# A change to a kernel

A Trainium2 kernel in raw Bass. Each change is traced through the code before it is run; then its result is given, and at the end why.

## The inputs

From the reference program:

~~~python
kernel_name = 'mk_decoder_preln_d1_seqx_r8_6795c0'
~~~

The reference program's inputs, by name, type and shape:

~~~text
x: float32 [128, 64, 128]
ctx_1024: float32 [128, 64, 128]
mask_BxS2_if1: int32 [128, 64]
L0_attn_Wq: float32 [128, 128]
L0_attn_Wk: float32 [128, 128]
L0_attn_Wv: float32 [128, 128]
L0_attn_Wo: float32 [128, 128]
L0_ffn_ln_scale: float32 [128]
L0_ffn_ln_bias: float32 [128]
L0_ffn_gate_w: float32 [8, 128]
L0_ffn_Wg: float32 [8, 128, 256]
L0_ffn_Wu: float32 [8, 128, 256]
L0_ffn_Wd: float32 [8, 256, 128]
L0_ffn_sWg: float32 [128, 256]
L0_ffn_sWu: float32 [128, 256]
L0_ffn_sWd: float32 [256, 128]
~~~

## The kernel

This version passes the check below. Parts that the changes do not touch are left out, as marked.

~~~python
import numpy as np
import concourse.bass as bass
from concourse import mybir
# ... lines 4 to 9 stand in the diff
AX = mybir.AxisListType.X
P = 128
SEQS, T, D = 128, 64, 128
TOKENS = SEQS * T
H, DH = 16, 8
HALF = DH // 2
TILES = TOKENS // P
GT = 4
GROUPS = TILES // GT
GS = GT * P // T
GN = GT * P
R, C = 8, 2
E9 = DH + 1
SHARED_FROM = GROUPS + 2
BEHIND = 4
RING = 4
E, INTER, TOP = 8, 256, 2
CH = INTER // P
LN_EPS, DEN_EPS, TOP_EPS = 1e-5, 1e-6, 1e-5
SCALE = DH ** -0.5
MASKED = -1e9 / SCALE
REGION = TOKENS + P
TILE_MAX = (TOP * TOKENS + E * (P - 1)) // P
SPARE = TILE_MAX - TOP * TOKENS // P
ROW = D + 2
NOWHERE = 1 << 20
UNROLL = 15
TURNS = TILE_MAX // UNROLL
LAG = 3
TILE_BITS = 7
C_STEPS = 21
X_FIRST = 4 * GT
B_LOADS = 4
SET_ZERO, SET_DVE = 9, 7
Y_RING = 4
CONST = {"ident": P, "causal": T, "cos": HALF, "sin": HALF, "row": R, "half": C, "order": E, "before": P,
         "region": E, "place": GT * TOP, "upto": E * E, "tile": TILE_MAX}
CONST_AT = dict(zip(CONST, np.cumsum([0, *CONST.values()])[:-1].tolist()))
CONST_N = sum(CONST.values())
def shape_constants():
    c = np.zeros((P, CONST_N), np.float32)
    def part(name):
        return c[:, CONST_AT[name]:CONST_AT[name] + CONST[name]]
    p = np.arange(P)
    part("ident")[:] = np.eye(P)
    part("causal")[:] = (p % T)[:, None] <= np.arange(T)[None, :]
    inv = np.float32(10000.0) ** (-np.arange(HALF, dtype=np.float32) / np.float32(HALF))
    ang = (p % T).astype(np.float32)[:, None] * inv[None, :].astype(np.float32)
    part("cos")[:] = np.cos(ang)
    part("sin")[:] = np.sin(ang)
    part("row")[:] = (p // DH % R)[:, None] == np.arange(R)[None, :]
    part("half")[:] = (p // T)[:, None] == np.arange(C)[None, :]
    part("order")[:] = np.arange(E, 0, -1)[None, :]
    part("before")[:] = p[:, None] < p[None, :]
    part("region")[:] = np.arange(E)[None, :] * REGION
    n = np.arange(GT * TOP)
    part("place")[:] = p[:, None] + (n // TOP * P + n % TOP * TOKENS)[None, :]
    part("upto")[:] = np.tril(np.ones((E, E))).reshape(1, -1)
    part("tile")[:] = np.arange(TILE_MAX)[None, :]
    return c
def on(g):
    return not isinstance(g, int) or 0 <= g < GROUPS
def since(g, first):
    return not isinstance(g, int) or g >= first
def decoder_block(nc, x, ctx, mask, wq, wk, wv, wo, ln_scale, ln_bias, gate_w, wg, wu, wd, swg, swu, swd,
                  consts, out):
    routed = nc.dram_tensor("routed", [E * REGION + SPARE * P, ROW], F32, kind="Internal").ap()
# ... lines 77 to 83 stand in the diff
        F_UP, F_HT, F_X, F_O = (0, 1, 2), (3, 4, 5), 6, 7
        X = sb("X", [P, TILES, D])
        xfT = sb("xfT", [P, TOKENS])
        con = sb("con", [P, CONST_N])
        wqkvT = sb("wqkvT", [P, 3 * D])
        woT = sb("woT", [P, D])
        gateT = sb("gateT", [P, E])
        gate_sum = sb("gate_sum", [P, E])
        lnp = sb("lnp", [P, 2])
        shared_up_w = sb("shared_up_w", [P, 2, INTER])
        shared_down_w = sb("shared_down_w", [P, CH, D])
        ones_row = sb("ones_row", [1, P], BF16)
        before = sb("before", [P, P], BF16)
        ones = sb("ones", [P, P], BF16)
        minus_half = sb("minus_half", [P, GT])
        epsilon = sb("epsilon", [P, GT])
        def const(name):
            return con[:, CONST_AT[name]:CONST_AT[name] + CONST[name]]
        ident, causal, cos, sin, row, halves, order = (
            const(n) for n in ("ident", "causal", "cos", "sin", "row", "half", "order"))
        a_stat = sb("a_stat", [P, GT, 6])
        a_mv = sb("a_mv", [P, GT, 2])
        a_rs = sb("a_rs", [P, GT])
        a_nm = sb("a_nm", [P, GT])
        a_xn = sb("a_xn", [P, GT, D])
        a_xnT = sb("a_xnT", [P, GN])
        qk = sb("qk", [P, GT * 2 * D])
        rot = sb("rot", [P, GT * 2 * D])
        phi = sb("phi", [P, GT * 2 * D])
        qT = sb("qT", [P, 2, GN])
        KQ = sb("KQ", [P, 2, 2, GS, C, T])
        Kc, Qc = KQ[:, 0], KQ[:, 1]
        Vblk = sb("Vblk", [P, 2, GS, R, C, E9])
        Qblk = sb("Qblk", [P, RING, R, T])
        Am = sb("Am", [P, 2, R * T])
        a_den = sb("a_den", [P, 2, R * C])
        a_rec = sb("a_rec", [P, 2, R * C])
        a_y = sb("a_y", [P, GT, D])
        a_yT = sb("a_yT", [P, GN])
        b_stat = sb("b_stat", [P, GT, 6])
        b_mv = sb("b_mv", [P, GT, 2])
# ... lines 125 to 129 left out
        maskB = sb("maskB", [P, GN], I32)
        ctxT = sb("ctxT", [P, 2, GN])
        bias_row = sb("bias_row", [1, 2, GN], BF16)
        Kblk = sb("Kblk", [P, RING, R, T])
        Cblk = sb("Cblk", [P, 2, GS, R // 2, C, 2, E9])
        mx = sb("mx", [P, GS, R])
        shift = sb("shift", [P, GS, R])
        Ex = sb("Ex", [P, 2, R * T])
        ExT = sb("ExT", [P, 2, R // 2, C, T])
        b_rec = sb("b_rec", [P, 2, R * C])
        b_y = sb("b_y", [P, 2, D])
        c_stat = sb("c_stat", [P, GT, 6])
        c_mv = sb("c_mv", [P, GT, 2])
        c_rs = sb("c_rs", [P, GT])
        c_nm = sb("c_nm", [P, GT])
        c_rs2 = sb("c_rs2", [P, GT])
        c_row = sb("c_row", [P, 2, GT, TOP, ROW])
        c_xfT = sb("c_xfT", [P, GN])
        c_p = sb("c_p", [P, GT, E])
        c_t = sb("c_t", [P, GT, E])
        c_pick = sb("c_pick", [P, TOP, GT, E])
        c_sel = sb("c_sel", [P, GT, E], BF16)
        c_m = sb("c_m", [P, GT])
        c_best = sb("c_best", [P, TOP, GT])
        c_pos = sb("c_pos", [P, GT, E])
        c_hit = sb("c_hit", [P, TOP, GT, E])
        c_at = sb("c_at", [P, GT, TOP])
        c_idx = sb("c_idx", [P, 2, GT, TOP], I32)
        c_place = sb("c_place", [P, GT, TOP])
        c_base = sb("c_base", [P, E])
        pad = sb("pad", [P, ROW])
        tick = sb("tick", [P, 2])
        t_cnt = sb("t_cnt", [1, E])
        t_int = sb("t_int", [1, E], I32)
        t_nt = sb("t_nt", [1, E])
        t_sq = sb("t_sq", [1, E, E])
        t_end = sb("t_end", [1, E])
        t_ge = Kblk[0:1, :, :, :].rearrange("p m r n -> p (m r n)")[:, 0:TILE_MAX * E].rearrange("p (n e) -> p n e", e=E)
        t_e = sb("t_e", [1, TILE_MAX])
        t_st = sb("t_st", [1, TILE_MAX])
        t_pad = sb("t_pad", [1, E], I32)
        t_expert = sb("t_expert", [1, TILE_MAX], I32)
        t_row = sb("t_row", [1, TILE_MAX], I32)
        wup = KQ[:, :, :, :, :, :].rearrange("p a m b c n -> p (a m b c n)").rearrange("p (e m i) -> p e m i", e=E, m=2)
        wdn = Qblk[:, :, :, :].rearrange("p m r n -> p (m r n)").rearrange("p (e c d) -> p e c d", e=E, c=CH)
# ... lines 175 to 182 stand in the diff
        y_in = Cblk[:, :, :, :, :, :, :].rearrange("p m b r c q e -> p (m b r c q e)")
        y_in2 = Kblk[:, :, :, :].rearrange("p m r n -> p (m r n)")
        names = """w_in x_in0 x_in1 x_in2 con_in s_in ffw_in set_z set_ps set_cp set_ps2 set_d
            a_st a_ag a_ve a_pw a_rsd a_xnd a_xnT_ps a_xnTd a_qk_ps a_qkd a_v_ps a_vd a_r2 a_r1 a_rt a_mn a_ex a_ph
            a_qT_ps a_qTd a_kT_ps a_kcd a_qb a_s a_am a_av a_dn a_rc a_yd a_yT_ps a_yTd a_o a_x1
            b_st b_ag b_ve b_pw b_rsd b_xnd b_qT_ps b_qcd b_in b_cT_ps b_cTd b_bi b_kb b_cb b_s b_mx b_mh
            b_e b_eT_ps b_eTd b_av b_rc b_yd b_x2
            c_st c_ag c_ve c_pw c_rsd c_xf c_cp c_v1 c_v2 c_ve2 c_rsd2 c_xfT_ps c_xfTd c_lg_ps c_ch c_lg c_ex c_seld
# ... lines 191 to 197 stand in the diff
        f_in = [S[f"f_in{u}"] for u in range(UNROLL)]
        f_out = [S[f"f_out{u}"] for u in range(UNROLL)]
        y_ld = [S[f"y_ld{u}"] for u in range(Y_RING)]
        block = stack.enter_context(nc.Block())
        tok = x.rearrange("(t s) k d -> (s k) t d", s=2)
        tok_out = out.rearrange("(t s) k d -> (s k) t d", s=2)
        ctx_v = ctx.rearrange("b k d -> k b d")
        ctx_p = ctx.rearrange("(t s) k d -> (s k) t d", s=2)
        mixed_v = mixed.rearrange("(o t p) d -> o p t d", o=TOP, p=P)
        def group(i):
            return bass.ds(i * GT, GT)
        def steps(eng, step):
            first, last = BEHIND + 2, GROUPS - BEHIND
            for s in range(-3, first):
                step(s, s % 2)
            with eng.Fori(first, last - 1, 2) as s:
                step(s, 0)
                step(s + 1, 1)
            for s in range(last, GROUPS + BEHIND + 1):
                step(s, s % 2)
        def slot_of(g, k):
            return (g, k) if 0 <= k < GS else (g - 1, k + GS) if k < 0 else (g + 1, k - GS)
        def s_is_last(s):
            return isinstance(s, int) and s == GROUPS + BEHIND - 1
        def shared_of(s, k):
            return (s - SHARED_FROM) * GS + k if isinstance(s, int) else -1
        def routed_slots(eng, slot):
            for u in range(UNROLL):
                slot(0, u)
            with eng.Fori(1, TURNS) as t:
                for u in range(UNROLL):
                    slot(t, u)
            for u in range(LAG):
                slot(TURNS, u)
        def tile_of(t, u, back):
            t, u = (t, u - back) if u >= back else (t - 1, u - back + UNROLL)
            return None if isinstance(t, int) and not 0 <= t < TURNS else (t, u)
        def is_first(t, u):
            return isinstance(t, int) and t == 0 and u == 0
        @block.sync
        def _(sp):
            sp.dma_start(con[:, :], consts).then_inc(S["con_in"], 16)
            for n, w in enumerate((wq, wk, wv, wo)):
# ... lines 241 to 246 left out
            def load_ctx(j):
                sp.dma_start(ctxP[:, :, :], ctx_p[:, group(j), :]).then_inc(S["b_in"], 16)
                for half in range(2):
                    sp.dma_start(ctxD[half * T:(half + 1) * T, :, :],
                                 ctx_v[:, bass.ds(j * GS, GS), :]).then_inc(S["b_in"], 16)
                sp.dma_start(maskB[:, :], mask[bass.ds(j * GS, GS), :].rearrange("b k -> (b k)")
                             .rearrange("(o n) -> o n", o=1).to_broadcast([P, GN])).then_inc(S["b_in"], 16)
            load_ctx(0)
            sp.dma_start(X[:, X_FIRST:TILES, :], tok[:, X_FIRST:TILES, :]).then_inc(S["x_in2"], 16)
            for n, w in enumerate((swg, swu)):
                sp.dma_start(shared_up_w[:, n, :], w).then_inc(S["s_in"], 16)
            sp.dma_start(shared_down_w[:, :, :], swd.rearrange("(c i) d -> i c d", c=CH)).then_inc(S["s_in"], 16)
# ... lines 259 to 272 left out
            for n, w in enumerate((wg, wu)):
                sp.dma_start(wup[:, :, n, :], w.rearrange("e d i -> d e i")).then_inc(S["ffw_in"], 16)
            for c in range(CH):
                sp.dma_start(wdn[:, :, c, :],
                             wd[:, c * P:(c + 1) * P, :].rearrange("e i d -> i e d")).then_inc(S["ffw_in"], 16)
            sp.wait_ge(S["t_done"], 1)
            for e in range(E):
                at = sp.value_load(t_pad[0:1, e:e + 1], min_val=e * REGION, max_val=e * REGION + TOKENS)
                sp.dma_start(routed[bass.ds(at, P), :], pad[:, :]).then_inc(S["t_padded"], 16)
# ... lines 282 to 285 left out
            def load_tile(t, u):
                at = sp.value_load(t_row[0:1, bass.ds(t * UNROLL + u, 1)], min_val=0,
                                   max_val=E * REGION + (SPARE - 1) * P)
                if since(t, 1):
                    sp.wait_ge(f_out[u], 16 * t)
                sp.dma_start(f_x[:, u, :], routed[bass.ds(at, P), :]).then_inc(f_in[u], 16)
            for u in range(UNROLL):
                load_tile(0, u)
            with sp.Fori(1, TURNS) as t:
                for u in range(UNROLL):
                    load_tile(t, u)
            for u in range(UNROLL):
                sp.wait_ge(f_out[u], 16 * TURNS)
            def load_mixed(i, u):
                sp.dma_start(y_in[:, u * GN:(u + 1) * GN].rearrange("p (t d) -> p t d", t=GT),
                             mixed_v[0][:, group(i), :]).then_inc(y_ld[u], 16)
                sp.dma_start(y_in2[:, u * GN:(u + 1) * GN].rearrange("p (t d) -> p t d", t=GT),
# ... lines 303 to 310 left out
        def _(pe):
# ... lines 312 to 320 left out
            def a_norm_T(f, d):
# ... lines 322 to 324 left out
                elif since(f, 1):
# ... lines 326 to 329 left out
            def a_project(f, h):
# ... lines 331 to 335 left out
                for m, bank in enumerate((FRONT1, FRONT0)):
# ... lines 337 to 349 left out
            def a_q_T(f, h, c):
# ... lines 351 to 357 left out
                v = phi[:, :].rearrange("p (t a d) -> p t a d", t=GT, a=2)
# ... lines 359 to 361 left out
            def a_k_T(f, h, d):
# ... lines 363 to 366 left out
                v = phi[:, :].rearrange("p (t a d) -> p t a d", t=GT, a=2)
# ... lines 368 to 378 left out
            def a_values_wait(a, k):
# ... lines 380 to 382 left out
                elif k == 0:
                    if not since(a, 1):
                        pe.wait_ge(S["set_cp"], 3)
                    pe.wait_ge(S["a_vd"], C * a + C)
                    if since(a, 1):
# ... lines 388 to 440 left out
            def b_probs_T(b, k):
                pe.wait_ge(S["b_e"], GS * b + k + 1)
                if since(b, 1) or k >= 1:
                    pe.wait_ge(S["b_eTd"], GS * b + k)
                for rp in range(R // 2):
                    ins = pe.transpose(banks[B_T][:, rp * P:(rp + 1) * P], Ex[:, k % 2, rp * P:(rp + 1) * P], ident)
                ins.then_inc(S["b_eT_ps"], 1)
            def b_values_wait(b, k):
# ... lines 449 to 451 left out
                elif k == 0:
                    pe.wait_ge(S["b_cb"], 4 * b + 4)
                    if since(b, 1):
# ... lines 455 to 493 left out
            def s_up(i):
# ... lines 495 to 498 left out
                for c in range(CH):
                    if i:
                        pe.wait_ge(S["s_hd"], CH * i + c - 1)
                    for m in range(2):
                        ins = pe.matmul(banks[S_UP[c][m]][:, :], shared_up_w[:, m, c * P:(c + 1) * P],
                                        xfT[:, i * GN:(i + 1) * GN], start=True, stop=True)
                    ins.then_inc(S["s_up"], 1)
            def s_down(i):
                pe.wait_ge(S["s_hd"], CH * i + CH)
# ... lines 508 to 511 left out
                for t in range(GT):
                    for c in range(CH):
                        ins = pe.matmul(banks[S_O[i % 2]][:, t * D:(t + 1) * D], s_h[:, i % 2, c, t * P:(t + 1) * P],
                                        shared_down_w[:, c, :], start=(c == 0), stop=(c == CH - 1))
                ins.then_inc(S["s_dn"], 1)
            def step(s, par):
                f, a, h, b, c, d = s + 1, s, s - 1, s - 2, s - 3, s - BEHIND
                odd = 1 - par
                for k in range(GS):
# ... lines 521 to 529 left out
                        a_out_T(h, f, d)
                    if k == 3 and on(h):
                        a_out(h, f)
                    if k == 4 and on(c):
                        c_norm_T(c, h, odd)
                    if k == 5 and on(f):
                        a_q_T(f, h, c)
                    if k == 7 and on(h):
                        b_norm_T(h, f)
                    if on(b):
                        b_scores(b, k, par)
                    last_b, n = slot_of(b, k - 1)
                    if on(last_b):
                        b_probs_T(last_b, n)
                    next_a, m = slot_of(a, k + 1)
                    if on(next_a):
                        a_scores(next_a, m, odd if m == 0 else par)
                    if on(a):
                        a_values_wait(a, k)
                    if on(last_b):
                        b_values_wait(last_b, n)
                    for r in range(R):
                        if on(a):
                            ins_a = a_values(k, par, r)
                        if on(last_b):
                            ins_b = b_values(n, par if k else odd, r)
                    if on(a):
                        ins_a.then_inc(S["a_av"], 1)
                    if on(last_b):
                        ins_b.then_inc(S["b_av"], 1)
                    if k == 4 and on(d):
                        c_positions(d, h)
                    if k == 5 and on(f):
                        a_k_T(f, h, d)
                    if k == 6 and on(c):
                        c_logits(c, f, d)
                    i = shared_of(s, k)
                    if i in range(GROUPS):
                        s_up(i)
                    if i in range(1, GROUPS + 1):
                        s_down(i - 1)
# ... lines 571 to 590 stand in the diff
                    ins = pe.transpose(banks[F_HT[u % 3]][:, c * P:(c + 1) * P],
                                       f_h[:, u % 3, c * P:(c + 1) * P], ident)
                ins.then_inc(S["f_hT_ps"], 1)
            def tile_down(t, u, e):
                n = t * UNROLL + u
                pe.wait_ge(S["f_hTd"], n + 1)
                if not is_first(t, u):
                    pe.wait_ge(S["f_yd"], n)
                for c in range(CH):
                    ins = pe.matmul(banks[F_O][:, 0:D], f_hT[:, u % 3, c * P:(c + 1) * P],
                                    wdn[:, bass.ds(e, 1), c, :].rearrange("p o d -> p (o d)"),
                                    start=(c == 0), stop=(c == CH - 1))
                ins.then_inc(S["f_dn"], 1)
            def slot(t, u):
# ... lines 605 to 615 stand in the diff
                    tile_down(*third, experts[u - LAG])
                if tile_of(t, u, 2):
                    hidden_T(*tile_of(t, u, 2))
            experts = {}
            routed_slots(pe, slot)
        @block.scalar
        def _(act):
            act.wait_ge(S["set_ps"], 1)
            act.copy(wqkvT[:, :], banks[0][:, 0:3 * D]).then_inc(S["set_cp"], 1)
            act.copy(woT[:, :], banks[0][:, 3 * D:4 * D]).then_inc(S["set_cp"], 1)
            act.wait_ge(S["set_ps2"], 1)
            act.copy(gate_sum[:, :], banks[1][:, E:2 * E]).then_inc(S["set_cp"], 1)
            def halves_of(bank, c):
                return banks[bank][c * T:(c + 1) * T, :].rearrange("p (b n) -> p b n", n=T)
            def normalise(i, src, rs, nm, dst, s_rs, s_xn):
                act.wait_ge(s_rs, i + 1)
                for t in range(GT):
                    act.activation(dst(t), src(t), ACT.Identity, bias=nm[:, t:t + 1], scale=rs[:, t:t + 1]).then_inc(s_xn, 1)
            def x_tile(i):
                return lambda t: X[:, bass.ds(i * GT + t, 1), :].rearrange("p o d -> p (o d)")
            def a_norm(f):
                if since(f, 1):
                    act.wait_ge(S["a_xnT_ps"], f)
                normalise(f, x_tile(f), a_rs, a_nm, lambda t: a_xn[:, t, :], S["a_rsd"], S["a_xnd"])
            def a_norm_evac(f):
                act.wait_ge(S["a_xnT_ps"], f + 1)
                act.copy(a_xnT[:, :], banks[FRONT0][:, :]).then_inc(S["a_xnTd"], 1)
            def a_qk_evac(f):
                if since(f, 1):
                    act.wait_ge(S["a_ph"], f)
                for m, bank in enumerate((FRONT1, FRONT0)):
                    act.wait_ge(S["a_qk_ps"], 2 * f + m + 1)
                    act.copy(qk[:, m * GN:(m + 1) * GN], banks[bank][:, :]).then_inc(S["a_qkd"], 1)
            def a_v_evac(f, par):
                if since(f, 2):
                    act.wait_ge(S["a_av"], GS * (f - 1))
                else:
                    act.wait_ge(S["set_z"], SET_ZERO)
                act.wait_ge(S["a_v_ps"], f + 1)
                for c in range(C):
                    rows = slice(c * T, (c + 1) * T)
                    act.copy(Vblk[rows, par, :, :, c, 0:DH],
# ... lines 658 to 664 left out
            def a_q_T_evac(f, par):
                act.wait_ge(S["a_qT_ps"], f + 1)
                if since(f, 2):
                    act.wait_ge(S["a_qb"], GS * (f - 1))
                act.copy(qT[:, par, :], banks[FRONT1][:, :]).then_inc(S["a_qTd"], 1)
            def a_k_T_evac(f, par):
                act.wait_ge(S["a_kT_ps"], f + 1)
                if since(f, 2):
                    act.wait_ge(S["a_s"], GS * (f - 1))
                for c in range(C):
                    act.copy(Kc[c * T:(c + 1) * T, par, :, c, :], halves_of(FRONT0, c)).then_inc(S["a_kcd"], 1)
            def a_out_evac(h):
                act.wait_ge(S["a_yT_ps"], h + 1)
                act.copy(a_yT[:, :], banks[FRONT0][:, :]).then_inc(S["a_yTd"], 1)
            def b_context(h, par, c):
                act.wait_ge(S["b_in"], B_LOADS * 16 * (h + 1))
                if since(h, 2):
# ... lines 682 to 686 left out
            def b_norm_evac(h, par):
                act.wait_ge(S["b_qT_ps"], h + 1)
                if since(h, 2):
                    act.wait_ge(S["b_s"], GS * (h - 1))
                for c in range(C):
                    act.copy(Qc[c * T:(c + 1) * T, par, :, c, :], halves_of(FRONT1, c)).then_inc(S["b_qcd"], 1)
            def b_exp(b, k):
                act.wait_ge(S["b_mh"], GS * b + k + 1)
                for r in range(R):
                    cols = slice(r * T, (r + 1) * T)
                    ins = act.activation(Ex[:, k % 2, cols], banks[B_S[k % 2]][:, cols], ACT.Exp,
                                         bias=shift[:, k, r:r + 1], scale=SCALE)
                ins.then_inc(S["b_e"], 1)
            def b_probs_evac(b, k):
                act.wait_ge(S["b_eT_ps"], GS * b + k + 1)
                act.copy(ExT[:, k % 2].rearrange("p r c q -> p (r c q)"), banks[B_T][:, :]).then_inc(S["b_eTd"], 1)
            def c_norm(c, par):
                if since(c, 2):
                    act.wait_ge(c_sc[par], 16 * TOP * GT // 2 * (c - par))
                normalise(c, x_tile(c), c_rs, c_nm, lambda t: c_row[:, par, t, 0, 0:D], S["c_rsd"], S["c_xf"])
            def c_norm_evac(c, par):
                act.wait_ge(S["c_xfT_ps"], c + 1)
                if since(c, 1):
                    act.wait_ge(S["c_lg_ps"], c)
                act.copy(c_xfT[:, :], banks[FRONT1][:, :]).then_inc(S["c_xfTd"], 1)
                act.copy(xfT[:, bass.ds(c * GN, GN)], banks[FRONT1][:, :]).then_inc(S["c_xfTd"], 1)
            def c_second_row(c, par):
                act.wait_ge(S["c_xf"], GT * c + GT)
                act.copy(c_row[:, par, :, 1, 0:D], c_row[:, par, :, 0, 0:D]).then_inc(S["c_cp"], 1)
# ... lines 716 to 718 left out
            def s_silu(i):
                for c in range(CH):
                    act.wait_ge(S["s_up"], i * CH + c + 1)
                    if i:
                        act.wait_ge(S["s_hd"], (i - 1) * CH + c + 1)
                    act.activation(s_sg[:, c, :], banks[S_UP[c][0]][:, :], ACT.Silu).then_inc(S["s_si"], 1)
            def step(s, par):
                e, f, a, h, b, c, d = s + 2, s + 1, s, s - 1, s - 2, s - 3, s - BEHIND
                odd = 1 - par
                for k in range(GS):
                    if k == 0 and on(f):
                        a_norm_evac(f)
                    if k == 1 and on(f):
                        a_qk_evac(f)
                    if k == 2 and on(f):
                        a_v_evac(f, odd)
                    if k == 2 and on(h):
                        a_out_evac(h)
                    if k == 3 and on(c):
                        c_norm(c, odd)
                    if k == 4 and on(f):
                        a_exp(f)
                    if k == 5 and on(f):
                        a_q_T_evac(f, odd)
                    if k == 6 and on(f):
                        a_k_T_evac(f, odd)
                    if k == 7 and on(h):
                        b_norm_evac(h, odd)
                    g, n = slot_of(b, k - 1)
                    if on(g):
                        b_probs_evac(g, n)
                    if k == 4 and on(c):
                        c_norm_evac(c, odd)
                    if on(b):
                        b_exp(b, k)
                    if k == 6 and on(c):
                        c_second_row(c, odd)
                    if shared_of(s, k) in range(GROUPS):
                        s_silu(shared_of(s, k))
                    if k in (1, 3) and on(h):
                        b_context(h, odd, k // 3)
                    if k == 5 and on(e):
                        a_norm(e)
                    if k == 7 and on(c):
                        c_exp(c)
            steps(act, step)
            act.wait_ge(S["s_ac"], GROUPS)
# ... lines 766 to 772 stand in the diff
            def tile_end(t, u):
                act.wait_ge(S["f_dn"], t * UNROLL + u + 1)
                act.activation(f_y[:, u, :], banks[F_O][:, 0:D], ACT.Copy, scale=f_x[:, u, D:D + 1]).then_inc(S["f_yd"], 1)
            def slot(t, u):
                for stage, back in ((tile_silu, 1), (tile_T_evac, 0), (tile_end, 3)):
                    tile = tile_of(t, u, back)
                    if tile:
                        stage(*tile)
            routed_slots(act, slot)
            for i in range(GROUPS):
                act.wait_ge(S["y_sum"], i + 1)
                act.dma_start(tok_out[:, group(i), :], X[:, group(i), :]).then_inc(S["y_st"], 16)
        @block.gpsimd
        def _(pool):
            pool.memset(rot[:, 0:P], 1.0).then_inc(S["set_z"], 1)
            pool.memset(pad[:, :], 0.0).then_inc(S["set_z"], 1)
            pool.memset(ones_row[:, :], 1.0).then_inc(S["set_z"], 1)
            pool.memset(ones[:, :], 1.0).then_inc(S["set_z"], 1)
            pool.memset(minus_half[:, :], -0.5).then_inc(S["set_z"], 1)
            pool.memset(epsilon[:, :], LN_EPS).then_inc(S["set_z"], 1)
            pool.memset(Vblk[:, :, :, :, :, :], 0.0).then_inc(S["set_z"], 1)
            pool.memset(Cblk[:, :, :, :, :, :, :], 0.0).then_inc(S["set_z"], 1)
            pool.wait_ge(S["set_z"], SET_ZERO - 1)
            pool.wait_ge(S["con_in"], 16)
            for m in range(2):
                for c in range(C):
                    mark = halves[:, c:c + 1].rearrange("p (a o) -> p a o", o=1)
                    pool.tensor_copy(Vblk[:, m, :, :, c, DH], mark.to_broadcast([P, GS, R]))
                    for q in range(2):
                        mark = halves[:, q:q + 1].rearrange("p (a o) -> p a o", o=1)
                        ins = pool.tensor_copy(Cblk[:, m, :, :, c, q, DH], mark.to_broadcast([P, GS, R // 2]))
            ins.then_inc(S["set_z"], 1)
            def carry_wait(u):
                return pool.tensor_tensor(tick[:, u:u + 1], minus_half[:, 0:1], minus_half[:, 0:1], ALU.add)
            rows = row.rearrange("p (r o) -> p r o", o=1).to_broadcast([P, R, T])
            def rsqrt(i, rs, nm, s_ve, s_pw, s_rs):
                pool.wait_ge(s_ve, 2 * i + 2)
                pool.tensor_tensor(rs[:, :], rs[:, :], minus_half[:, :], ALU.pow).then_inc(s_pw, 1)
                pool.wait_ge(s_pw, i + 1)
                pool.tensor_tensor(nm[:, :], nm[:, :], rs[:, :], ALU.mult).then_inc(s_rs, 1)
            def c_variance(c):
# ... lines 814 to 824 left out
            def a_block(g, k, par):
                if k == 0:
                    pool.wait_ge(S["a_qTd"], g + 1)
                if since(g, 1) or k >= RING:
                    pool.wait_ge(S["a_s"], GS * g + k - RING + 1)
                build(Qblk, qT[:, par, :], k).then_inc(S["a_qb"], 1)
            def b_block(g, k, par):
                if k == 0:
                    pool.wait_ge(S["b_cTd"], g + 1)
                if since(g, 1) or k >= RING:
                    pool.wait_ge(S["b_s"], GS * g + k - RING + 1)
                build(Kblk, ctxT[:, par, :], k).then_inc(S["b_kb"], 1)
            def a_rope(f):
                pool.wait_ge(S["a_qkd"], 2 * f + 2)
                if since(f, 1):
                    pool.wait_ge(S["a_kT_ps"], f)
                src = qk[:, :].rearrange("p (n s f) -> p n s f", s=2, f=HALF)
                dst = phi[:, :].rearrange("p (n s f) -> p n s f", s=2, f=HALF)
                for half in range(2):
                    pool.tensor_tensor(dst[:, :, half, :], src[:, :, 1 - half, :],
                                       sin.rearrange("p (o f) -> p o f", o=1).to_broadcast([P, GT * 2 * H, HALF]),
                                       ALU.mult).then_inc(S["a_r2"], 1)
            def c_scatter(d, par, t):
                if t == 0:
                    pool.wait_ge(S["c_idxd"], d + 1)
                    pool.wait_ge(S["c_cp"], d + 1)
                    pool.wait_ge(S["c_ch"], C_STEPS * d + C_STEPS)
                    if since(d, 1):
                        pool.wait_ge(S["c_tick"], d)
                    carry_wait(1).then_inc(S["c_tick"], 1)
                for n in range(TOP):
                    pool.indirect_dma_start(routed[:, :], bass.IndirectOffsetOnAxis(ap=c_idx[:, par, t, n:n + 1], axis=0),
                                            c_row[:, par, t, n, :], None, bounds_check=E * REGION - 1, oob_is_err=False)\
                        .then_inc(c_sc[par], 16)
            def step(s, par):
                e, f, a, h, b, c, d = s + 2, s + 1, s, s - 1, s - 2, s - 3, s - BEHIND
                odd = 1 - par
                for k in range(GS):
                    if k < 5 and on(a):
                        a_block(a, k + 3, par)
                    if k == 6 and on(f):
                        a_block(f, 0, odd)
                    if k == 6 and on(h):
                        rsqrt(h, b_rs, b_nm, S["b_ve"], S["b_pw"], S["b_rsd"])
                    for n in {6: (1,), 7: (2,)}.get(k, ()):
                        if on(f):
                            a_block(f, n, odd)
                    g, n = slot_of(b, k + 3)
                    if on(g):
                        b_block(g, n, odd if n < 3 else par)
                    if k == 2 and on(f):
                        a_rope(f)
                    if k == 2 and on(c):
                        rsqrt(c, c_rs, c_nm, S["c_ve"], S["c_pw"], S["c_rsd"])
                    if k == 4 and on(c):
                        c_variance(c)
                    if k == 3 and on(e):
                        rsqrt(e, a_rs, a_nm, S["a_ve"], S["a_pw"], S["a_rsd"])
                    if k >= 6 and on(d):
                        c_scatter(d, par, k - 6)
# ... lines 885 to 890 stand in the diff
                    pool.wait_ge(S["f_tick"], t * UNROLL + u)
                carry_wait(0).then_inc(S["f_tick"], 1)
                pool.indirect_dma_start(mixed[:, :],
                                        bass.IndirectOffsetOnAxis(ap=f_x[:, u, D + 1:D + 2].bitcast(I32), axis=0),
                                        f_y[:, u, :], None, bounds_check=TOP * TOKENS - 1, oob_is_err=False)\
                    .then_inc(f_out[u], 16)
            def slot(t, u):
                tile = tile_of(t, u, LAG)
                if tile:
                    tile_scatter(*tile)
            routed_slots(pool, slot)
        @block.vector
        def _(dve):
            dve.memset(KQ[:, :, :, :, :, :], 0.0).then_inc(S["set_d"], 1)
            dve.wait_ge(S["set_z"], 2)
            dve.memset(pad[:, D + 1:D + 2].bitcast(I32), NOWHERE).then_inc(S["set_d"], 1)
            dve.wait_ge(S["con_in"], 16)
            dve.tensor_copy(before[:, :], const("before")).then_inc(S["set_d"], 1)
            dve.tensor_copy(c_base[:, :], const("region")).then_inc(S["set_d"], 1)
            dve.tensor_copy(c_place[:, :, :].rearrange("p t n -> p (t n)"), const("place")).then_inc(S["set_d"], 1)
            dve.wait_ge(S["w_in"], 7 * 16)
            dve.wait_ge(S["set_ps"], 1)
            dve.tensor_scalar(gateT[:, :], banks[1][:, 0:E], lnp[:, 0:1], None, ALU.mult).then_inc(S["set_d"], 1)
            dve.tensor_scalar(rot[:, P:P + E], banks[1][:, 0:E], lnp[:, 1:2], None, ALU.mult).then_inc(S["set_d"], 1)
            dve.wait_ge(S["set_cp"], 3)
            def statistics(i, src, stat, mv, rs, nm, s_st, s_ag, s_ve, s_xn):
                for t in range(GT):
                    dve.bn_stats(stat[:, t, :], src(t)).then_inc(s_st, 1)
                dve.wait_ge(s_st, GT * i + GT)
                if since(i, 1):
                    dve.wait_ge(s_xn, GT * i)
                dve.memset(rs[:, :], LN_EPS)
                for t in range(GT):
                    dve.bn_aggr(mv[:, t, :], stat[:, t, :]).then_inc(s_ag, 1)
                dve.wait_ge(s_ag, GT * i + GT)
                dve.tensor_tensor(rs[:, :], rs[:, :], mv[:, :, 1], ALU.add).then_inc(s_ve, 1)
                dve.tensor_scalar(nm[:, :], mv[:, :, 0], -1.0, None, ALU.mult).then_inc(s_ve, 1)
            def x_tile(i):
                return lambda t: X[:, bass.ds(i * GT + t, 1), :].rearrange("p o d -> p (o d)")
            def a_statistics(f):
                dve.wait_ge(S["x_in2" if since(f, X_FIRST // GT) else "x_in1" if f else "x_in0"], 16)
# ... lines 932 to 939 left out
            def a_rotate2(f):
                dve.wait_ge(S["a_r1"], f + 1)
                dve.wait_ge(S["a_r2"], 2 * f + 2)
                for half, op in ((0, ALU.subtract), (1, ALU.add)):
                    v = rot[:, :].rearrange("p (n s f) -> p n s f", s=2, f=HALF)[:, :, half, :]
                    w = phi[:, :].rearrange("p (n s f) -> p n s f", s=2, f=HALF)[:, :, half, :]
                    dve.tensor_tensor(v, v, w, op).then_inc(S["a_rt"], 1)
            def a_feature(f):
                dve.wait_ge(S["a_ex"], f + 1)
                dve.scalar_tensor_tensor(phi[:, :], rot[:, :], 0.0, qk[:, :], ALU.max, ALU.add).then_inc(S["a_ph"], 1)
# ... lines 950 to 955 left out
            def a_divide(g, m):
# ... lines 957 to 962 left out
                if m == 0 and since(g, 1):
# ... lines 964 to 977 left out
            def b_norm(h):
                if since(h, 1):
                    dve.wait_ge(S["b_qT_ps"], h)
                dve.wait_ge(S["b_rsd"], h + 1)
                for t in range(GT):
                    dve.tensor_scalar(b_xn[:, t, :], x_tile(h)(t), b_mv[:, t, 0:1], b_rs[:, t:t + 1], ALU.subtract, ALU.mult)\
                        .then_inc(S["b_xnd"], 1)
            def b_context(h, par):
                dve.wait_ge(S["b_cT_ps"], h + 1)
                dve.wait_ge(S["b_in"], B_LOADS * 16 * (h + 1))
                if since(h, 2):
# ... lines 989 to 999 left out
            def b_divide(g, m):
# ... lines 1001 to 1013 left out
                xs = X[:, bass.ds(g * GT + 2 * m, 2), :]
# ... lines 1015 to 1029 left out
            def c_softmax(c):
# ... lines 1031 to 1037 left out
                dve.tensor_tensor(c_p[:, :, :], c_p[:, :, :], per_token(c_m[:, :]), ALU.subtract).then_inc(S["c_lg"], 1)
# ... lines 1039 to 1057 left out
            def c_weights(d, par):
# ... lines 1059 to 1065 left out
                chain(dve.tensor_scalar(c_place[:, :, :], c_place[:, :, :], float(GN), None, ALU.add), C_STEPS)
# ... lines 1067 to 1087 left out
            def tiles_per_expert():
                dve.wait_ge(S["c_read"], GROUPS)
                dve.tensor_copy(t_pad[:, :], c_base[0:1, :])
                link(dve.tensor_tensor(t_cnt[:, :], c_base[0:1, :], const("region")[0:1, :], ALU.subtract))
# ... lines 1092 to 1097 left out
            def tiles():
# ... lines 1099 to 1105 left out
                link(dve.tensor_tensor(t_st[:, :], tile_n, t_st[:, :], ALU.subtract))
# ... lines 1107 to 1109 left out
            def s_hidden(i):
                for c in range(CH):
                    dve.wait_ge(S["s_si"], i * CH + c + 1)
# ... lines 1113 to 1119 left out
            def step(s, par):
                e, f, a, h, b, c, d = s + 2, s + 1, s, s - 1, s - 2, s - 3, s - BEHIND
                odd = 1 - par
                for k in range(GS):
# ... lines 1124 to 1132 left out
                        a_mask(a, k)
                    if k == 2 and on(f):
                        a_rotate(f)
                    if k == 4 and on(f):
                        a_feature(f)
                    if on(b):
                        b_max(b, k)
                    if k == 0 and on(h):
                        b_context(h, odd)
                    if k == 0 and on(d):
                        c_probabilities(d)
                    if k == 1 and on(c):
                        c_statistics(c)
                    if k == 2 and on(d):
                        c_first(d)
                    if k == 3 and on(h):
                        a_residual(h)
                    if k == 3 and on(f):
                        a_rotate2(f)
                    if k == 3 and on(d):
                        c_second(d)
                    if k == 4 and on(d):
                        c_weights(d, par)
                    if k == 5 and on(d):
                        c_index(d, par)
                    if k == 6 and s_is_last(s):
                        tiles_per_expert()
                    if k == 7 and s_is_last(s):
                        tiles()
                    if k == 5 and on(h):
                        b_statistics(h)
                    if k == 6 and on(h):
                        b_norm(h)
                    if k == 7 and on(c):
                        c_softmax(c)
                    if k == 7 and on(s + 3):
                        a_statistics(s + 3)
                    i = shared_of(s, k)
                    if i in range(GROUPS):
                        s_hidden(i)
# ... lines 1173 to 1178 stand in the diff
                                  ALU.mult).then_inc(S["f_hd"], 1)
            def hidden_evac(t, u):
# ... lines 1181 to 1187 stand in the diff
            routed_slots(dve, slot)
            for i in range(GROUPS):
                u = i % Y_RING
                dve.wait_ge(y_ld[u], 32 * (i // Y_RING + 1))
                xs = X[:, group(i), :].rearrange("p t d -> p (t d)")
                dve.tensor_tensor(xs, xs, y_in[:, u * GN:(u + 1) * GN], ALU.add).then_inc(S["y_ad"], 1)
                dve.wait_ge(S["y_ad"], i + 1)
                dve.tensor_tensor(xs, xs, y_in2[:, u * GN:(u + 1) * GN], ALU.add).then_inc(S["y_sum"], 1)
_INS = ["x", "ctx_1024", "mask_BxS2_if1", "L0_attn_Wq", "L0_attn_Wk", "L0_attn_Wv", "L0_attn_Wo", "L0_ffn_ln_scale",
        "L0_ffn_ln_bias", "L0_ffn_gate_w", "L0_ffn_Wg", "L0_ffn_Wu", "L0_ffn_Wd", "L0_ffn_sWg", "L0_ffn_sWu",
        "L0_ffn_sWd"]
def kernel(**inputs):
    import numpy as _np
    import concourse.bacc as _bacc
    from concourse import mybir as _mybir
    from concourse.bass_utils import run_bass_kernel_spmd as _run
    nc = _bacc.Bacc("TRN2", target_bir_lowering=False, num_devices=1)
    arrays, args = {}, []
    for name in _INS:
        a = _np.ascontiguousarray(inputs[name])
        arrays[f"in_{name}"] = a
        args.append(nc.dram_tensor(f"in_{name}", a.shape, _mybir.dt.from_np(a.dtype), kind="ExternalInput").ap())
    a = shape_constants()
    arrays["shape_constants"] = a
    args.append(nc.dram_tensor("shape_constants", a.shape, _mybir.dt.from_np(a.dtype), kind="ExternalInput").ap())
    args.append(nc.dram_tensor("block_out", (SEQS, T, D), _mybir.dt.float32, kind="ExternalOutput").ap())
    decoder_block(nc, *args)
    r = _run(nc, [arrays], core_ids=[0])
    return r.results[0]["block_out"]
~~~

## The check

Each version is built for the chip and then run in the instruction-level simulator with its race detector on. The run must end, and the outputs must be finite and agree with the reference within bounds. A version can fail by a data race, a semaphore race, a deadlock, NaN or inf, wrong values, a read of memory that it has not written, or a refusal by the build. The simulator fills memory that was never written with NaN and refuses most reads of bytes that still belong to an earlier tile.

## Change 1, to the kernel above

~~~diff
--- before.py
+++ after.py
@@ -4,6 +4,7 @@
 from contextlib import ExitStack
 F32 = mybir.dt.float32
 BF16 = mybir.dt.bfloat16
+F32R = mybir.dt.float32r
 I32 = mybir.dt.int32
 ALU = mybir.AluOpType
 ACT = mybir.ActivationFunctionType
@@ -77,7 +78,11 @@
     mixed = nc.dram_tensor("mixed", [TOP * TOKENS, D], F32, kind="Internal").ap()
     with ExitStack() as stack:
         def sb(name, shape, dt=F32):
+            room_of[name] = nc.sbuf_base
             return stack.enter_context(nc.sbuf_tensor(name, shape, dt))
+        def in_room_of(other, name, shape, dt):
+            return nc.alloc_sbuf_tensor_at(name, shape, dt, offset=room_of[other])
+        room_of = {}
         banks = [stack.enter_context(nc.psum_tensor(f"bank{n}", [P, 512], F32)) for n in range(8)]
         A_S, A_O, FRONT0, B_S, B_T, B_O, FRONT1 = 0, 1, 2, (3, 4), 5, 6, 7
         S_UP, S_O = ((0, 1), (3, 4)), (5, 6)
@@ -175,8 +180,12 @@
         s_sg = phi[:, :].rearrange("p (c n) -> p c n", c=CH)
         s_h = Vblk[:, :, :, :, :, :].rearrange("p m b r c e -> p (m b r c e)")[:, 0:2 * CH * GN]\
             .rearrange("p (m c n) -> p m c n", m=2, c=CH)
+        WUP_N = E * 2 * INTER
+        wup_hi = in_room_of("xfT", "wup_hi", [P, E, 2, INTER], F32R)
+        wup_lo = in_room_of("KQ", "wup_lo", [P, E, 2, INTER], F32R)
         f_x = sb("f_x", [P, UNROLL, ROW])
-        f_xT = sb("f_xT", [P, 3, P])
+        f_xT_hi = in_room_of("phi", "f_xT_hi", [P, 3, P], F32R)
+        f_xT_lo = in_room_of("Ex", "f_xT_lo", [P, 3, P], F32R)
         f_sg, f_h, f_hT = (room[:, n * 3 * INTER:(n + 1) * 3 * INTER].rearrange("p (m i) -> p m i", i=INTER)
                            for room, n in ((qk[:, :], 0), (rot[:, :], 0), (Am[:, :, :].rearrange("p m n -> p (m n)"), 0)))
         f_y = sb("f_y", [P, UNROLL, D])
@@ -191,7 +200,7 @@
             c_ps c_posd c_hitd c_atd c_read c_idxd c_tick c_sc0 c_sc1
             t_ch t_done t_spare t_padded
             s_up s_si s_hd s_dn s_ac
-            f_in0 f_in1 f_in2 f_in3 f_in4 f_in5 f_in6 f_in7 f_in8 f_in9 f_in10 f_in11 f_in12 f_in13 f_in14 f_xT_ps f_xTd f_up f_si f_hd f_hT_ps f_hTd f_dn f_yd f_tick f_out0 f_out1 f_out2 f_out3 f_out4 f_out5 f_out6 f_out7 f_out8 f_out9 f_out10 f_out11 f_out12 f_out13 f_out14
+            f_in0 f_in1 f_in2 f_in3 f_in4 f_in5 f_in6 f_in7 f_in8 f_in9 f_in10 f_in11 f_in12 f_in13 f_in14 f_xT_ps f_xTd f_xTl w_hi w_lo f_up f_si f_hd f_hT_ps f_hTd f_dn f_yd f_tick f_out0 f_out1 f_out2 f_out3 f_out4 f_out5 f_out6 f_out7 f_out8 f_out9 f_out10 f_out11 f_out12 f_out13 f_out14
             y_ld0 y_ld1 y_ld2 y_ld3 y_ad y_sum y_st""".split()
         S = {n: stack.enter_context(nc.semaphore(n)) for n in names}
         c_sc = [S["c_sc0"], S["c_sc1"]]
@@ -571,20 +580,23 @@
             steps(pe, step)
             pe.wait_ge(S["s_ac"], GROUPS)
             pe.wait_ge(S["ffw_in"], (2 + CH) * 16)
+            pe.wait_ge(S["w_lo"], E)
             pe.wait_ge(S["t_done"], 1)
             def tile_T(t, u):
                 n = t * UNROLL + u
                 pe.wait_ge(f_in[u], 16 * t + 16)
                 if not is_first(t, u):
-                    pe.wait_ge(S["f_xTd"], n)
+                    pe.wait_ge(S["f_xTl"], n)
                 pe.transpose(banks[F_X][:, 0:P], f_x[:, u, 0:D], ident).then_inc(S["f_xT_ps"], 1)
             def expert_of(t, u):
                 return pe.value_load(t_expert[0:1, bass.ds(t * UNROLL + u, 1)], min_val=0, max_val=E - 1)
             def tile_up(t, u, e):
-                pe.wait_ge(S["f_xTd"], t * UNROLL + u + 1)
-                pe.matmul(banks[F_UP[u % 3]][:, :], f_xT[:, u % 3, :],
-                          wup[:, bass.ds(e, 1), :, :].rearrange("p o m i -> p (o m i)"), start=True, stop=True)\
-                    .then_inc(S["f_up"], 1)
+                pe.wait_ge(S["f_xTl"], t * UNROLL + u + 1)
+                for n, (x_part, w_part) in enumerate(((f_xT_hi, wup_hi), (f_xT_lo, wup_hi), (f_xT_hi, wup_lo))):
+                    ins = pe.matmul(banks[F_UP[u % 3]][:, :], x_part[:, u % 3, :],
+                                    w_part[:, bass.ds(e, 1), :, :].rearrange("p o m i -> p (o m i)"),
+                                    start=(n == 0), stop=(n == 2))
+                ins.then_inc(S["f_up"], 1)
             def hidden_T(t, u):
                 pe.wait_ge(S["f_hd"], t * UNROLL + u + 1)
                 for c in range(CH):
@@ -605,11 +617,11 @@
                 last, third = tile_of(t, u, 1), tile_of(t, u, LAG)
                 if u == 0 and last:
                     experts[-1] = expert_of(*last)
-                if last:
-                    tile_up(*last, experts[u - 1])
                 if tile_of(t, u, 0):
                     experts[u] = expert_of(t, u)
                     tile_T(t, u)
+                if last:
+                    tile_up(*last, experts[u - 1])
                 if third and u - LAG < -1:
                     experts[u - LAG] = expert_of(*third)
                 if third:
@@ -766,7 +778,9 @@
             def tile_T_evac(t, u):
                 n = t * UNROLL + u
                 act.wait_ge(S["f_xT_ps"], n + 1)
-                act.copy(f_xT[:, u % 3, :], banks[F_X][:, 0:P]).then_inc(S["f_xTd"], 1)
+                if since(t, 1) or u >= 3:
+                    act.wait_ge(S["f_up"], n - 2)
+                act.copy(f_xT_hi[:, u % 3, :], banks[F_X][:, 0:P]).then_inc(S["f_xTd"], 1)
             def tile_silu(t, u):
                 act.wait_ge(S["f_up"], t * UNROLL + u + 1)
                 act.activation(f_sg[:, u % 3, :], banks[F_UP[u % 3]][:, 0:INTER], ACT.Silu).then_inc(S["f_si"], 1)
@@ -885,6 +899,13 @@
                     if k < 2 and on(d - 1):
                         c_scatter(d - 1, odd, k + 2)
             steps(pool, step)
+            pool.wait_ge(S["ffw_in"], (2 + CH) * 16)
+            pool.wait_ge(S["s_up"], CH * -(-WUP_N // GN))
+            for e in range(E):
+                pool.tensor_copy(wup_hi[:, e, :, :], wup[:, e]).then_inc(S["w_hi"], 1)
+            for e in range(E):
+                pool.wait_ge(S["w_hi"], e + 1)
+                pool.tensor_tensor(wup_lo[:, e, :, :], wup[:, e], wup_hi[:, e, :, :], ALU.subtract).then_inc(S["w_lo"], 1)
             def tile_scatter(t, u):
                 pool.wait_ge(S["f_yd"], t * UNROLL + u + 1)
                 if not is_first(t, u):
@@ -1173,6 +1194,13 @@
                     if i in range(1, GROUPS + 1):
                         s_add(i - 1)
             steps(dve, step)
+            def tile_low(t, u):
+                n = t * UNROLL + u
+                dve.wait_ge(S["f_xTd"], n + 1)
+                if since(t, 1) or u >= 3:
+                    dve.wait_ge(S["f_up"], n - 2)
+                dve.tensor_tensor(f_xT_lo[:, u % 3, :], banks[F_X][:, 0:P], f_xT_hi[:, u % 3, :], ALU.subtract)\
+                    .then_inc(S["f_xTl"], 1)
             def hidden(t, u):
                 dve.wait_ge(S["f_si"], t * UNROLL + u + 1)
                 dve.tensor_tensor(f_h[:, u % 3, :], f_sg[:, u % 3, :], banks[F_UP[u % 3]][:, INTER:2 * INTER],
@@ -1181,7 +1209,7 @@
                 dve.wait_ge(S["f_hT_ps"], t * UNROLL + u + 1)
                 dve.tensor_copy(f_hT[:, u % 3, :], banks[F_HT[u % 3]][:, 0:INTER]).then_inc(S["f_hTd"], 1)
             def slot(t, u):
-                for stage, back in ((hidden, 1), (hidden_evac, 2)):
+                for stage, back in ((tile_low, 0), (hidden, 1), (hidden_evac, 2)):
                     tile = tile_of(t, u, back)
                     if tile:
                         stage(*tile)
~~~

### Trace

1. Diff in order.
 - Alias `F32R`.
 - `sb` records `nc.sbuf_base` in `room_of`; `in_room_of` places a tensor at a recorded offset.
 - `wup_hi` lies in xfT's room, `wup_lo` in KQ's, `f_xT_hi` in phi's, `f_xT_lo` in Ex's; `f_xT` goes.
 - Semaphores `f_xTl`, `w_hi`, `w_lo` are added.
 - PE: wait on `w_lo`; `tile_T` waits on `f_xTl`; `tile_up` becomes three matmuls into `F_UP[u % 3]`.
 - PE slot: `tile_up` moves behind `tile_T`.
 - ACT: `tile_T_evac` gains an `f_up` wait and writes `f_xT_hi`.
 - Pool: two loops build `wup_hi` and `wup_lo`.
 - DVE: new `tile_low`, first stage of each slot.

2. Names and sizes. `room_of = {}` stands before the first `sb` call, so the closure is bound in time. WUP_N = 8·2·256 = 4096 elements, 16384 bytes. xfT is 8192·4 = 32768 bytes, so `wup_hi` takes its first half. KQ is 2·2·8·2·64 = 4096 elements, exactly `wup_lo`. `f_xT_hi` and `f_xT_lo` are 3·128·4 = 1536 bytes each; phi and Ex hold 4096 each. SBUF use falls by `f_xT`'s 1536 bytes. The printed semaphore names come to 155.

3. Does `wup_hi` overwrite xfT columns that the shared expert still needs? `wup_hi` covers tokens 0 to 4095, groups 0 to 7. Pool waits `S["s_up"], CH * -(-WUP_N // GN)` = 2·8 = 16. `s_up(i)` increments once per c, after the second matmul; the Trainium skill's TensorE page states that matmuls complete in program order, so 16 means groups 0 to 7 have been read. Groups 8 to 15 read columns from 4096 up, beyond the 16384 bytes. The ACT writes of xfT for groups 0 to 7 precede their reads by waits in left-out lines that `s_up` already needed. The threshold matches the size exactly.

4. Is `wup` loaded when Pool reads it? Pool waits `ffw_in` ≥ (2+2)·16 = 64, which is all four DMAs, so no partial count can meet it. The wait that frees KQ before the load is in left-out lines of sync, unchanged.

5. `wup_lo` lies over `wup` itself. Could a difference destroy something not yet read? For e = 0: `wup_hi[:, 0]` is copied, `w_hi` = 1; the second loop waits `w_hi` ≥ 1 and writes `wup[:, 0] - wup_hi[:, 0]` onto the same bytes. For e = 7 the wait is 8. Each output element replaces the input element of the same index, and expert e touches only its own 512 elements. PE waits `w_lo` ≥ 8 before the first routed matmul, and the last difference stands behind all eight copies. Pool needs only PE's shared phase and the weight loads, none of which waits for `w_lo`, so this closes without a cycle.

6. Could `f_xT_hi` hit live `s_sg`, which fills phi? ACT reaches `tile_T_evac` only after `act.wait_ge(S["s_ac"], GROUPS)`. `s_down` waits for `s_hd`, whose producer reads `s_sg`, and the shared accumulation follows that. Ex was last read by the PE transposes counted in `b_eT_ps`, on which ACT waited long before its first `f_xTd`; DVE writes `f_xT_lo` after that `f_xTd`. Besides `b_exp`'s writes, no other use of Ex is printed.

7. Bank 6, F_X: now ACT and DVE both read it. Do they meet, or meet the next transpose? For tile n ACT waits `f_xT_ps` ≥ n+1; DVE waits `f_xTd` ≥ n+1, so ACT's read has ended; PE's `tile_T(n+1)` waits `f_xTl` ≥ n+1, so DVE's read has ended. For n = 0 the chain is 1, 1, 1; for n = 20 it is 21, 21, 21. The three accesses are strictly serial, as the Trainium skill's PSUM page requires of different engines on one bank.

8. Ring of three. Tile 3 overwrites slot 0: ACT waits `f_up` ≥ 1, tile 0's third matmul. Does DVE also finish reading `f_xT_hi` slot 0? `tile_up(0)` waited on `f_xTl` ≥ 1, so yes, transitively. DVE's own write of `f_xT_lo` has the same `f_up` wait. For t = 0, u = 0..2 no earlier routed tile exists. In the loop `since(t, 1)` is true and n−2 = 15t+u−2; 15 is a multiple of 3, so slots agree across turns. At n = 134 the wait is 132, tile 131.

9. Is F_UP free for `tile_up(n-1)` in slot n? The bank last held tile n−4. `hidden_T(n-4)` ran in PE slot n−2 after `f_hd` ≥ n−3, which covers the DVE read and, through `f_si`, ACT's. The move within the slot does not change this. The bank receives one group, `start` at n = 0 and `stop` at n = 2, so nothing else clears its bits.

10. Does the move deadlock? PE slot n: `tile_T(n)` needs `f_xTl` ≥ n, DVE slot n−1's first stage. That needs ACT's `tile_T_evac(n-1)`, behind `tile_silu(n-2)`, which needs PE's `tile_up(n-2)` of slot n−1. In slot n ACT first needs `tile_up(n-1)`, which needs `f_xTl` ≥ n; then evacuates tile n; DVE runs `tile_low(n)`, `hidden(n-1)`, then `hidden_evac(n-2)`, which needs PE's `hidden_T(n-2)` of slot n. That needs `hidden(n-2)` from DVE slot n−1, and `tile_down(n-3)` needs DVE and ACT of slot n−1. Every edge goes back a slot or more, or forward within it. In the old order, `tile_up` first, the waits also close; either way no cycle forms.

11. Tail and keys: slots (9, 0..2) have no `tile_of(..., 0)`, so transposes, evacuations and `tile_low` stop at tile 134; slot (9,0) loads `experts[-1]` before `tile_up`. In other slots `experts[u - 1]` is not disturbed by storing `experts[u]` earlier.

12. Operands: `tile_low` has one PSUM input and one SBUF input, all starting at partition 0; Pool touches SBUF only; the matmul output is 512 fp32, one bank. Both matmul operands are F32R in every term and each comes from an instruction writing F32R. hi·hi + lo·hi + hi·lo drops only lo·lo, second order in the rounding, so values should stay near fp32. What the builder makes of overlapping placed tensors or of F32R rules, the Trainium skill does not say; no printed line breaks a stated rule.

13. No fault was found. The riskiest new access is Pool writing `wup_hi` into xfT while the shared expert still runs; `pool.wait_ge(S["s_up"], CH * -(-WUP_N // GN))` closes it. Next is DVE's second read of bank 6, closed by `f_xTd` before and `f_xTl` after. The forecast is a pass, with residual doubt on the F32R and placement checks of the build.

Verdict before the run: it passes the check (chance of passing: 80 in 100).

### Result

The version passed the check.

## Why change 1 passed

A near version was refused by the build:

~~~text
AssertionError: ran out of SBUF while allocating tensor f_y (dt.float32[128, 15, 128]); need 7680B, have 6400B (base=222944, top=229344)
  line 1239, in kernel: decoder_block(nc, *args)
  line 188, in decoder_block: f_y = sb("f_y", [P, UNROLL, D])
  line 81, in sb: return stack.enter_context(nc.sbuf_tensor(name, shape, dt))
~~~

From that version to this one:

~~~diff
--- before.py
+++ after.py
@@ -79,5 +79,9 @@
     with ExitStack() as stack:
         def sb(name, shape, dt=F32):
+            room_of[name] = nc.sbuf_base
             return stack.enter_context(nc.sbuf_tensor(name, shape, dt))
+        def in_room_of(other, name, shape, dt):
+            return nc.alloc_sbuf_tensor_at(name, shape, dt, offset=room_of[other])
+        room_of = {}
         banks = [stack.enter_context(nc.psum_tensor(f"bank{n}", [P, 512], F32)) for n in range(8)]
         A_S, A_O, FRONT0, B_S, B_T, B_O, FRONT1 = 0, 1, 2, (3, 4), 5, 6, 7
@@ -178,10 +182,9 @@
             .rearrange("p (m c n) -> p m c n", m=2, c=CH)
         WUP_N = E * 2 * INTER
-        wup_hi = xfT[:, 0:WUP_N].bitcast(F32R).rearrange("p (e m i) -> p e m i", e=E, m=2)
-        wup_lo = KQ[:, :, :, :, :, :].rearrange("p a m b c n -> p (a m b c n)").bitcast(F32R)\
-            .rearrange("p (e m i) -> p e m i", e=E, m=2)
+        wup_hi = in_room_of("xfT", "wup_hi", [P, E, 2, INTER], F32R)
+        wup_lo = in_room_of("KQ", "wup_lo", [P, E, 2, INTER], F32R)
         f_x = sb("f_x", [P, UNROLL, ROW])
-        f_xT_hi = sb("f_xT_hi", [P, 3, P], F32R)
-        f_xT_lo = sb("f_xT_lo", [P, 3, P], F32R)
+        f_xT_hi = in_room_of("phi", "f_xT_hi", [P, 3, P], F32R)
+        f_xT_lo = in_room_of("Ex", "f_xT_lo", [P, 3, P], F32R)
         f_sg, f_h, f_hT = (room[:, n * 3 * INTER:(n + 1) * 3 * INTER].rearrange("p (m i) -> p m i", i=INTER)
                            for room, n in ((qk[:, :], 0), (rot[:, :], 0), (Am[:, :, :].rearrange("p m n -> p (m n)"), 0)))
@@ -900,8 +903,8 @@
             pool.wait_ge(S["s_up"], CH * -(-WUP_N // GN))
             for e in range(E):
-                pool.tensor_copy(wup_hi[:, e], wup[:, e]).then_inc(S["w_hi"], 1)
+                pool.tensor_copy(wup_hi[:, e, :, :], wup[:, e]).then_inc(S["w_hi"], 1)
             for e in range(E):
                 pool.wait_ge(S["w_hi"], e + 1)
-                pool.tensor_tensor(wup_lo[:, e], wup[:, e], wup_hi[:, e], ALU.subtract).then_inc(S["w_lo"], 1)
+                pool.tensor_tensor(wup_lo[:, e, :, :], wup[:, e], wup_hi[:, e, :, :], ALU.subtract).then_inc(S["w_lo"], 1)
             def tile_scatter(t, u):
                 pool.wait_ge(S["f_yd"], t * UNROLL + u + 1)
~~~

The easiest place to break was space. The message puts the base at 222944 and the top at 229344, so 6400 bytes were left where `f_y` needs 15·128·4 = 7680, a shortfall of 1280.

In the near version both `f_xT_hi` and `f_xT_lo` were new `sb` tensors of 3·128·4 = 1536 bytes, 3072 together. The kernel before the change held one `f_xT` of 1536 at that point, so it had 7936 bytes and 256 to spare after `f_y`; the second tensor overdrew that.

Here `in_room_of("phi", ...)` and `in_room_of("Ex", ...)` place both in rooms of 4096 bytes that already exist, so 9472 bytes are free when `f_y` is allocated and 1792 remain after it. The deciding rule, that the allocations must fit under the top, comes from the message.

Sharing rooms is safe by the waits. ACT writes `f_xT_hi` into phi's room only after `act.wait_ge(S["s_ac"], GROUPS)`, and DVE writes `f_xT_lo` into Ex's room only after `f_xTd`. `wup_hi` fills the first 16384 bytes of xfT after `s_up` ≥ 16, which ends the reads of groups 0 to 7. The other difference, placed F32R tensors instead of bitcast views for the weights, was not tested: the near version made the views before it stopped at `f_y`, but its build did not reach the instructions that use them.

On a chip. No chip run of this version is shown, and a pass in the simulator leaves that open.

The trace in hindsight. The forecast was right. Step 2 decided it: it sized both tensors at 1536 bytes, fitted them into 4096-byte rooms and found that SBUF use falls by 1536. Step 13 named the `wup_hi` write as the riskiest access; that line also matters, but the near version fell on space.

Recounted: 155 semaphores, 4096 weight elements, `s_up` at 16, the last tile 134 with wait 132.

Steps 3, 4 and 6 rest partly on left-out lines: the waits behind `s_up`, the wait before the weight load, and the increment of `s_ac`. Step 12 left open whether the build takes overlapping placed tensors and F32R operands; the result settles that for the build and simulator only.

To carry over. When a change splits one buffer into two in a nearly full SBUF, add the bytes of the new allocations, and for any tensor placed in another's room check its size and the wait that ends the old reads.
